# A change to a kernel

A Trainium2 kernel in raw Bass. Each change is traced through the code before it is run; then its result is given, and at the end why.

## The inputs

From the reference program:

~~~python
kernel_name = 'mk_early_fusion_d1_tok_img1024_r4_94bd29'
~~~

The reference program's inputs, by name, type and shape:

~~~text
x: float32 [32, 3, 96, 96]
txt: float32 [32, 32, 256]
L0_tok_W: float32 [256, 768]
L0_tok_b: float32 [256]
L0_tok_pos_embd: float32 [1, 36, 256]
L0_attn_Wqkv: float32 [768, 256]
L0_attn_Wg: float32 [16, 256]
L0_attn_bg: float32 [16]
L0_attn_Wb: float32 [16, 256]
L0_attn_bb: float32 [16]
L0_attn_Wout: float32 [256, 256]
L0_ffn_router_w: float32 [256, 8]
L0_ffn_w1: float32 [8, 256, 256]
L0_ffn_w2: float32 [8, 256, 256]
L0_ffn_shared_gate_up: float32 [256, 512]
L0_ffn_shared_down: float32 [256, 256]
L0_ffn_shared_gate_w: float32 [256, 1]
~~~

## The kernel

This version passes the check below. Parts that the changes do not touch are left out, as marked.

~~~python
from contextlib import ExitStack
import concourse.bass as bass
from concourse import mybir
F32 = mybir.dt.float32
U32 = mybir.dt.uint32
ALU = mybir.AluOpType
ACT = mybir.ActivationFunctionType
AX = mybir.AxisListType
P = 128
B = 32
D = 256
KD = D // P
H, DH = 16, 16
PATCHES, TXT = 36, 32
T = PATCHES + TXT
STEPS = P // B
TILES = T // STEPS
PATCH_TILES = PATCHES // STEPS
PD = 768
KP = PD // P
HG = 4
GH = H // HG
GW = GH * DH
GC = 3 * GW + 2 * GH
E = 8
F = 256
EPS_LN = 1e-5
EPS_N2 = 1e-24
BANK = 512
MOVES = 16 * 4
assert STEPS == HG == 4
def fused_block(nc, patches, txt, w_patch, patch_bias, w_qkvg, gate_bias, w_out, w_router, w_up, w_down,
                w_shared_up, w_shared_down, selector, identity, out):
    with ExitStack() as ctx:
        def sb(name, shape, dt=F32):
            return ctx.enter_context(nc.sbuf_tensor(name, shape, dt))
        def sem(name):
            return ctx.enter_context(nc.semaphore(name))
        wp = sb("wp", [P, KP, D])
        pbias = sb("pbias", [STEPS + 1, PATCH_TILES, D])
        sel = sb("sel", [STEPS + 1, P])
        wq = sb("wq", [P, KD, HG * GC])
        gbias = sb("gbias", [P, 2 * GH])
        wo = sb("wo", [P, KD, D])
        wr = sb("wr", [P, KD, E + 1])
        wu = sb("wu", [P, E, KD, F])
        wd = sb("wd", [P, E, KD, D])
        wsu = sb("wsu", [P, KD, 2 * F])
        wsd = sb("wsd", [P, KD, D])
        ident = sb("ident", [P, P])
        minus_half = sb("minus_half", [P, 2 * GH * STEPS])
        iota8 = sb("iota8", [P, E])
        xin = sb("xin", [P, 2, KP, P])
        h_all = sb("h_all", [P, TILES, D])
        xn = sb("xn", [P, D])
        xT = sb("xT", [P, KD, P])
        qkvg = sb("qkvg", [P, HG * GC])
        rin = sb("rin", [P, 2, STEPS, GC])
        sq = sb("sq", [P, STEPS, 2 * GW])
# ... lines 60 to 72 left out
        S = sb("S", [P, 2, GH, DH, DH])
# ... lines 74 to 113 left out
        acc = sb("acc", [P, 2, D])
        qkvg_dram = nc.dram_tensor("qkvg_dram", [2, P, HG * GC], F32).ap()
        o_dram = nc.dram_tensor("o_dram", [2, P, STEPS * GW], F32).ap()
        bank = [ctx.enter_context(nc.psum_tensor(f"bank{i}", [P, BANK], F32)) for i in range(5)]
        oq = ctx.enter_context(nc.psum_tensor("oq", [P, STEPS, GH * DH], F32))
        decayed = ctx.enter_context(nc.psum_tensor("decayed", [P, GH, DH, DH], F32))
        ld_patch, ld_attn, ld_txt, ld_router, ld_up, ld_down, ld_shared = (
            sem(n) for n in ("ld_patch", "ld_attn", "ld_txt", "ld_router", "ld_up", "ld_down", "ld_shared"))
        xin_in, rin_in, otok_in, acc_free, qkvg_out, o_out = (
            [sem(f"{n}{k}") for k in range(2)]
            for n in ("xin_in", "rin_in", "otok_in", "acc_free", "qkvg_out", "o_out"))
        const_ready = sem("const_ready")
        pe_h, pe_xT, pe_qkv, pe_oT, pe_wout, pe_x2T, pe_router, pe_up, pe_gu, pe_down, pe_oq = (
            sem(n) for n in ("pe_h", "pe_xT", "pe_qkv", "pe_oT", "pe_wout", "pe_x2T", "pe_router", "pe_up", "pe_gu",
                             "pe_down", "pe_oq"))
        act_h, act_xT, act_qkv, act_oT, act_x2T, act_hs, act_sg, act_sq, act_gt, act_t9, act_decay, act_xn, act_x2n = (
            sem(n) for n in ("act_h", "act_xT", "act_qkv", "act_oT", "act_x2T", "act_hs", "act_sg", "act_sq",
                             "act_gt", "act_t9", "act_decay", "act_xn", "act_x2n"))
        pool_rstd1, pool_rstd2, pool_inv, pool_qprod, pool_folded, pool_prep, pool_o2 = (
            sem(n) for n in ("pool_rstd1", "pool_rstd2", "pool_inv", "pool_qprod", "pool_folded", "pool_prep",
                             "pool_o2"))
        (dve_st1, dve_st2, dve_h1, dve_gz, dve_n2, dve_n2c, dve_gates, dve_kqr, dve_kq, dve_prod, dve_rsum,
         dve_u, dve_outer, dve_state, dve_o1, dve_o, dve_logits, dve_z9, dve_route, dve_comb, dve_acc,
         dve_gu, dve_gsum) = (
            sem(n) for n in ("dve_st1", "dve_st2", "dve_h1", "dve_gz", "dve_n2", "dve_n2c", "dve_gates", "dve_kqr",
                             "dve_kq", "dve_prod", "dve_rsum", "dve_u", "dve_outer", "dve_state", "dve_o1", "dve_o",
                             "dve_logits", "dve_z9", "dve_route", "dve_comb", "dve_acc", "dve_gu", "dve_gsum"))
        block = ctx.enter_context(nc.Block())
        def stages(i):
            return {"A": 0 <= i + 2 < TILES, "patch": 0 <= i + 2 < PATCH_TILES, "B": 0 <= i + 1 < TILES,
                    "R": 0 <= i < TILES, "O": 0 <= i - 1 < TILES, "M": 0 <= i - 2 < TILES}
        FIRST, LAST = -2, TILES + 1
        def run(eng, body):
            def peeled(first, last):
                for i in range(first, last):
                    body(i, i % 2, stages(i), lambda off: (i + off) // 2)
            def pairs(first, last):
                with eng.Fori(0, (last - first) // 2) as pair:
                    for n in range(2):
                        c = first + n
                        body(pair * 2 + c, c % 2, stages(c), lambda off: pair + (c + off) // 2)
            peeled(FIRST, 3)
            pairs(3, PATCH_TILES - 2)
            pairs(PATCH_TILES - 2, TILES - 2)
            peeled(TILES - 2, LAST + 1)
        bank_order = [
            [("x2T", "M", -2, act_x2T, 1, 1), ("router", "M", -2, dve_logits, 1, 1), ("xT", "A", 2, act_xT, 1, 1),
             ("oT", "O", -1, act_oT, 1, 1), ("qkv1", "A", 2, act_qkv, 2, 2), ("gu", "M", -2, dve_gu, 1, 1)],
            [("up2", "M", -2, act_hs, 4, 3), ("up3", "M", -2, act_hs, 4, 4), ("down2", "M", -2, dve_acc, 5, 3),
             ("downS", "M", -2, dve_acc, 5, 5)],
            [("up0", "M", -2, act_hs, 4, 1), ("wout", "O", -1, dve_h1, 1, 1), ("qkv0", "A", 2, act_qkv, 2, 1)],
            [("h", "patch", 2, act_h, 1, 1), ("up1", "M", -2, act_hs, 4, 2), ("down1", "M", -2, dve_acc, 5, 2)],
            [("down0", "M", -2, dve_acc, 5, 1), ("down3", "M", -2, dve_acc, 5, 4)],
        ]
        bank_of = {group[0]: n for n, order in enumerate(bank_order) for group in order}
        def take(pe, name, i, st, before):
            for b, order in enumerate(bank_order):
                names = [g[0] for g in order]
                if name in names:
                    at = names.index(name)
                    back = [(g, 0, st) for g in reversed(order[:at])] + [(g, -1, before) for g in reversed(order)]
                    for (_, stage, off, s, per, nth), turn, live in back:
                        if live[stage]:
                            pe.wait_ge(s, (i + (off + turn)) * per + nth)
                            break
                    return bank[b]
        @block.sync
        def _(sp):
            sp.dma_start(wp[:], w_patch).then_inc(ld_patch, 16)
            sp.dma_start(pbias[:], patch_bias).then_inc(ld_patch, 16)
            sp.dma_start(sel[:], selector).then_inc(ld_patch, 16)
            sp.dma_start(xin[:, 0], patches[0]).then_inc(xin_in[0], 16)
            sp.dma_start(ident[:], identity).then_inc(ld_attn, 16)
            sp.dma_start(wq[:], w_qkvg).then_inc(ld_attn, 16)
            sp.dma_start(gbias[:], gate_bias).then_inc(ld_attn, 16)
            sp.dma_start(wo[:], w_out).then_inc(ld_attn, 16)
            sp.dma_start(wr[:], w_router).then_inc(ld_router, 16)
            sp.dma_start(wu[:], w_up).then_inc(ld_up, 16)
            sp.dma_start(wd[:], w_down).then_inc(ld_down, 16)
            sp.dma_start(wsu[:], w_shared_up).then_inc(ld_shared, 16)
            sp.dma_start(wsd[:], w_shared_down).then_inc(ld_shared, 16)
            sp.dma_start(h_all[:, PATCH_TILES:TILES], txt).then_inc(ld_txt, 16)
            def body(i, par, st, half):
                if st["O"]:
                    sp.wait_ge(dve_o, i)
                    sp.dma_start(o_dram[1 - par], og[:]).then_inc(o_out[1 - par], 16)
                    sp.wait_ge(o_out[1 - par], (half(-1) + 1) * 16)
                    for s in range(STEPS):
                        sp.dma_start(otok[s * B:(s + 1) * B],
                                     o_dram[1 - par, :, s * GW:(s + 1) * GW].rearrange("(g b) c -> b g c", g=HG))\
                          .then_inc(otok_in[1 - par], 16)
                if st["patch"]:
                    if not isinstance(i, int) or i > FIRST:
                        sp.wait_ge(pe_h, i + 2)
                    sp.dma_start(xin[:, 1 - par], patches[i + 3]).then_inc(xin_in[1 - par], 16)
                if st["A"]:
                    sp.wait_ge(act_qkv, (i + 3) * 2)
                    sp.dma_start(qkvg_dram[par], qkvg[:]).then_inc(qkvg_out[par], 16)
                if st["A"]:
                    if not isinstance(i, int) or i >= 0:
                        sp.wait_ge(pool_qprod, (i + 1) * STEPS)
                    sp.wait_ge(qkvg_out[par], (half(2) + 1) * 16)
                    for g in range(HG):
                        sp.dma_start(rin[g * B:(g + 1) * B, par],
                                     qkvg_dram[par, :, g * GC:(g + 1) * GC].rearrange("(s b) c -> b s c", s=STEPS))\
                          .then_inc(rin_in[par], 16)
                if st["M"]:
                    sp.wait_ge(dve_acc, (i - 1) * 5)
                    sp.dma_start(out[i - 2], acc[:, par]).then_inc(acc_free[par], 16)
            run(sp, body)
            for k in range(2):
                sp.wait_ge(acc_free[k], 16 + 16 * ((TILES + 1 - k) // 2))
        @block.tensor
        def _(pe):
            def matmuls(dst, pairs, done=None):
                for n, (l, r) in enumerate(pairs):
                    mm = pe.matmul(dst, l, r, start=(n == 0), stop=(n == len(pairs) - 1))
                if done is not None:
                    mm.then_inc(done, 1)
            def body(i, par, st, half):
                before = stages(i - 1) if isinstance(i, int) else st
                first = isinstance(i, int) and i == FIRST
                def up(k):
                    dst = take(pe, f"up{k}", i, st, before)
                    if isinstance(i, int) and i == 2:
                        pe.wait_ge(ld_up, 16)
                    for e in range(2):
                        for f in range(KD):
                            c = (e * KD + f) * P
                            matmuls(dst[:, c:c + P],
                                    [(wu[:, 2 * k + e, d, f * P:(f + 1) * P], x2T[:, par, d, :]) for d in range(KD)],
                                    pe_up if (e, f) == (1, KD - 1) else None)
                def down(k):
                    dst = take(pe, f"down{k}", i, st, before)
                    if isinstance(i, int) and i == 2:
                        pe.wait_ge(ld_down, 16)
                    pe.wait_ge(act_hs, (i - 2) * 4 + k + 1)
                    for e in range(2):
                        matmuls(dst[:, e * D:(e + 1) * D],
                                [(hs[:, k, e, f, :], wd[:, 2 * k + e, f, :]) for f in range(KD)],
                                pe_down if e else None)
                def turned(name, s, src):
                    dst = take(pe, name, i, st, before)
                    for d in range(KD):
                        tr = pe.transpose(dst[:, d * P:(d + 1) * P], src[:, d * P:(d + 1) * P], ident[:])
                    tr.then_inc(s, 1)
                def read_out(tile, pair):
                    pe.wait_ge(pool_folded, tile * STEPS + 2 * pair + 2)
                    if pair == 0 and (not isinstance(i, int) or i >= 1):
                        pe.wait_ge(dve_o1, tile)
                    matmuls(oq[:, 2 * pair:2 * pair + 2, :].rearrange("p s c -> p (s c)"),
                            [(ident[:], folded[:, pair].rearrange("p s c j -> p (s c) j")[:, :, j])
                             for j in range(DH // 2)], pe_oq)
                if st["M"]:
                    pe.wait_ge(act_x2n, i - 1)
                    turned("x2T", pe_x2T, x2n)
                    dst = take(pe, "router", i, st, before)
                    if isinstance(i, int) and i == 2:
                        pe.wait_ge(ld_router, 16)
                    pe.wait_ge(act_x2T, i - 1)
                    matmuls(dst[:, 0:E + 1], [(x2T[:, par, d, :], wr[:, d, :]) for d in range(KD)], pe_router)
                if st["patch"]:
                    dst = take(pe, "h", i, st, before)
                    if first:
                        pe.wait_ge(ld_patch, 48)
                    pe.wait_ge(xin_in[par], (half(2) + 1) * 16)
                    pe.matmul(dst[:, 0:D], sel[:], pbias[:, i + 2, :], start=True, stop=False)
                    for d in range(KP):
                        mm = pe.matmul(dst[:, 0:D], xin[:, par, d, :], wp[:, d, :], start=False, stop=(d == KP - 1))
                    mm.then_inc(pe_h, 1)
                if st["M"]:
                    up(0)
                    up(1)
                if st["O"]:
                    read_out(i - 1, 1)
                if st["M"]:
                    down(0)
                    up(2)
                    down(1)
                if st["A"]:
                    if first:
                        pe.wait_ge(ld_attn, 64)
                    pe.wait_ge(act_xn, i + 3)
                    turned("xT", pe_xT, xn)
                if st["O"]:
                    pe.wait_ge(otok_in[1 - par], (half(-1) + 1) * MOVES)
                    turned("oT", pe_oT, otok)
                if st["M"]:
                    up(3)
                if st["O"]:
                    dst = take(pe, "wout", i, st, before)
                    pe.wait_ge(act_oT, i)
                    matmuls(dst[:, 0:D], [(oT[:, d, :], wo[:, d, :]) for d in range(KD)], pe_wout)
                if st["R"]:
                    read_out(i, 0)
                if st["A"]:
                    pe.wait_ge(act_xT, i + 3)
                    cols = HG * GC // 2
                    for n in range(2):
                        dst = take(pe, f"qkv{n}", i, st, before)
                        matmuls(dst[:, 0:cols], [(xT[:, d, :], wq[:, d, n * cols:(n + 1) * cols]) for d in range(KD)],
                                pe_qkv)
                if st["M"]:
                    down(2)
                    dst = take(pe, "gu", i, st, before)
                    if isinstance(i, int) and i == 2:
                        pe.wait_ge(ld_shared, 32)
                    for f in range(2 * KD):
                        matmuls(dst[:, f * P:(f + 1) * P],
                                [(wsu[:, d, f * P:(f + 1) * P], x2T[:, par, d, :]) for d in range(KD)],
                                pe_gu if f == 2 * KD - 1 else None)
                    down(3)
                    dst = take(pe, "downS", i, st, before)
                    pe.wait_ge(dve_gu, i - 1)
                    matmuls(dst[:, 0:D], [(hsh[:, f, :], wsd[:, f, :]) for f in range(KD)], pe_down)
            run(pe, body)
        @block.scalar
        def _(act):
            act.preload_act_table_set("silu_and_others")
            def body(i, par, st, half):
                def decay(s):
                    act.wait_ge(dve_state, i * STEPS + s + 1)
                    if s == 0:
                        act.wait_ge(dve_gates, i + 1)
                    for g in range(GH):
                        act.activation(decayed[:, g], S[:, (s + 1) % 2, g], ACT.Copy,
                                       scale=gates[:, par, s, 0, g:g + 1]).then_inc(act_decay, 1)
                def hidden(k):
                    act.wait_ge(pe_up, (i - 2) * 4 + k + 1)
                    if not isinstance(i, int) or i >= 3:
                        act.wait_ge(pe_down, (i - 3) * 5 + k + 1)
                    act.activation(hs[:, k].rearrange("p e f t -> p (e f t)"), bank[bank_of[f"up{k}"]][:], ACT.Silu)\
                       .then_inc(act_hs, 1)
                def evacuate(name, dst, waited, count, done):
                    act.wait_ge(waited, count)
                    act.activation(dst, bank[bank_of[name]][:, 0:D], ACT.Copy).then_inc(done, 1)
                def normalised(which, dst, src, ready, count, done):
                    act.wait_ge(ready, count)
                    if which == 0:
                        act.activation(carried[:], shift[:, 0], ACT.Copy)
                    act.activation(dst, src, ACT.Identity, bias=shift[:, which], scale=rstd[:, which]).then_inc(done, 1)
                if st["M"]:
                    evacuate("x2T", x2T[:, par].rearrange("p d t -> p (d t)"), pe_x2T, i - 1, act_x2T)
                if st["patch"]:
                    evacuate("h", h_all[:, i + 2, :], pe_h, i + 3, act_h)
                if st["M"]:
                    hidden(0)
                    hidden(1)
                if st["R"]:
                    decay(0)
                if st["B"]:
                    act.wait_ge(rin_in[1 - par], (half(1) + 1) * MOVES)
                    if not isinstance(i, int) or i >= 0:
                        act.wait_ge(dve_n2, i + 1)
                    act.activation(sq[:], rin[:, 1 - par, :, 0:2 * GW], ACT.Square).then_inc(act_sq, 1)
                if st["M"]:
                    act.wait_ge(dve_z9, (i - 1) * 2)
                    act.activation(t9[:], z9[:], ACT.Tanh, scale=0.5).then_inc(act_t9, 1)
                    hidden(2)
                if st["A"]:
                    if not isinstance(i, int) or i > FIRST:
                        act.wait_ge(pe_xT, i + 2)
                    normalised(0, xn[:], h_all[:, i + 2, :], pool_rstd1, (i + 3) * 2, act_xn)
                if st["R"]:
                    decay(1)
                if st["A"]:
                    evacuate("xT", xT[:].rearrange("p d t -> p (d t)"), pe_xT, i + 3, act_xT)
                if st["O"]:
                    evacuate("oT", oT[:].rearrange("p d t -> p (d t)"), pe_oT, i, act_oT)
                if st["B"]:
                    act.wait_ge(dve_gz, i + 2)
                    act.activation(gt[:], gz[:], ACT.Tanh, scale=0.5).then_inc(act_gt, 1)
                if st["M"]:
                    hidden(3)
                if st["R"]:
                    decay(2)
                if st["A"]:
                    cols = HG * GC // 2
                    for n in range(2):
                        act.wait_ge(pe_qkv, (i + 2) * 2 + n + 1)
                        if n == 0 and (not isinstance(i, int) or i > FIRST):
                            act.wait_ge(qkvg_out[1 - par], (half(1) + 1) * 16)
                        act.activation(qkvg[:, n * cols:(n + 1) * cols], bank[bank_of[f"qkv{n}"]][:, 0:cols],
                                       ACT.Copy).then_inc(act_qkv, 1)
                if st["M"]:
                    act.wait_ge(pe_gu, i - 1)
                    if not isinstance(i, int) or i >= 3:
                        act.wait_ge(dve_gu, i - 2)
                    act.activation(sg[:].rearrange("p f t -> p (f t)"), bank[bank_of["gu"]][:, 0:F], ACT.Silu)\
                       .then_inc(act_sg, 1)
                if st["O"]:
                    if not isinstance(i, int) or i >= 2:
                        act.wait_ge(pe_x2T, i - 1)
                    normalised(1, x2n[:], h1[:, 1 - par], pool_rstd2, i * 2, act_x2n)
                if st["R"]:
                    decay(3)
            run(act, body)
        @block.gpsimd
        def _(pool):
            PREP = 6
            pool.memset(minus_half[:], -0.5).then_inc(const_ready, 1)
            pool.iota(topi[:], pattern=[[1, 8]], base=0, channel_multiplier=0).then_inc(const_ready, 1)
            pool.wait_ge(const_ready, 2)
            pool.tensor_copy(iota8[:], topi[:]).then_inc(const_ready, 1)
            pool.wait_ge(const_ready, 3)
            def body(i, par, st, half):
                def read_out(s):
                    at = i * STEPS + s
                    pool.wait_ge(dve_state, at + 1)
                    if not isinstance(i, int) or at >= 1:
                        pool.wait_ge(pool_folded, at)
                    q = rin[:, par, s, 0:GW].rearrange("p (h d) -> p h d", h=GH)
                    pool.tensor_tensor(qprod[:], S[:, (s + 1) % 2], q.unsqueeze(2).to_broadcast([P, GH, DH, DH]),
                                       ALU.mult).then_inc(pool_qprod, 1)
                    qrows = qprod[:].rearrange("p h r d -> p (h r) d")
                    pool.wait_ge(pool_qprod, at + 1)
                    if not isinstance(i, int) or i >= 1:
                        pool.wait_ge(pe_oq, i * 2 - 1 + s // 2)
                    pool.tensor_tensor(folded[:, s // 2, s % 2], qrows[:, :, 0:DH // 2], qrows[:, :, DH // 2:DH], ALU.add)\
                        .then_inc(pool_folded, 1)
                def deviation(which, s, tile, stats):
                    pool.wait_ge(stats, (tile + 1) * 4)
                    if not isinstance(i, int) or tile >= 1:
                        pool.wait_ge((act_xn, act_x2n)[which], tile)
                    pool.tensor_tensor(rstd[:, which], veps[:, which], minus_half[:, 0:1], ALU.pow).then_inc(s, 1)
                    pool.wait_ge(s, tile * 2 + 1)
                    pool.tensor_tensor(shift[:, which], mneg[:, which], rstd[:, which], ALU.mult).then_inc(s, 1)
                def heads(ap):
                    return ap.rearrange("p s (h d) -> p s h d", h=GH)
                def over_width(ap):
                    return ap.unsqueeze(3).to_broadcast([P, STEPS, GH, DH])
                def norms():
                    pool.wait_ge(dve_n2c, i + 2)
                    if not isinstance(i, int) or i >= 0:
                        pool.wait_ge(dve_kq, i + 1)
                    pool.tensor_tensor(inv[:].rearrange("p s k h -> p (s k h)"),
                                       n2c[:].rearrange("p s k h -> p (s k h)"), minus_half[:],
                                       ALU.pow).then_inc(pool_inv, 1)
# ... lines 452 to 492 left out
        def _(dve):
            PREP, ROUTE = 6, 12
            dve.memset(S[:, 1], 0.0).then_inc(dve_state, 1)
            for k in range(2):
                dve.memset(acc[:, k], 0.0).then_inc(acc_free[k], 16)
            dve.wait_ge(const_ready, 3)
            def body(i, par, st, half):
                inner = not isinstance(i, int)
                def moments(which, src, s, tile):
                    dve.bn_stats(stat[:, which], src).then_inc(s, 1)
                def mean_and_variance(which, s, tile, used):
                    dve.wait_ge(s, tile * 4 + 1)
                    if inner or tile >= 1:
                        dve.wait_ge(used, tile * 2)
                    dve.memset(carrier[:], 0.0)
                    dve.bn_aggr(mv[:, which], stat[:, which]).then_inc(s, 1)
                def variance_plus_epsilon(which, s, tile):
                    dve.wait_ge(s, tile * 4 + 2)
                    dve.tensor_scalar(veps[:, which], mv[:, which, 1:2], EPS_LN, None, ALU.add).then_inc(s, 1)
                    dve.tensor_scalar(mneg[:, which], mv[:, which, 0:1], -1.0, None, ALU.mult).then_inc(s, 1)
                def residual():
                    dve.wait_ge(pe_wout, i)
                    dve.tensor_tensor(h1[:, 1 - par], bank[bank_of["wout"]][:, 0:D], h_all[:, i - 1, :], ALU.add)\
                       .then_inc(dve_h1, 1)
                def norm_1_moments():
                    if st["patch"]:
                        dve.wait_ge(act_h, i + 3)
                    else:
                        dve.wait_ge(ld_txt, 16)
                    moments(0, h_all[:, i + 2, :], dve_st1, i + 2)
                def norm_1_mean():
                    mean_and_variance(0, dve_st1, i + 2, pool_rstd1)
                def norm_1_epsilon():
                    variance_plus_epsilon(0, dve_st1, i + 2)
                def norm_2_moments():
                    dve.wait_ge(dve_h1, i)
                    moments(1, h1[:, 1 - par], dve_st2, i - 1)
                def norm_2_mean():
                    mean_and_variance(1, dve_st2, i - 1, pool_rstd2)
                def norm_2_epsilon():
                    variance_plus_epsilon(1, dve_st2, i - 1)
                def add_expert(n):
                    k, e = n // 2, n % 2
                    if e == 0:
                        dve.wait_ge(pe_down, (i - 2) * 5 + k + 1)
                        if k == 0:
                            dve.wait_ge(dve_comb, i - 1)
                            dve.wait_ge(acc_free[par], (half(-2) + 1) * 16)
                        else:
                            dve.wait_ge(dve_acc, (i - 2) * 5 + k)
                    else:
                        dve.wait_ge(dve_gsum, (i - 2) * 4 + k + 1)
                    dve.scalar_tensor_tensor(acc[:, par],
                                             bank[bank_of[f"down{k}" if k < 4 else "downS"]][:, e * D:(e + 1) * D],
                                             comb[:, par, n:n + 1], h1[:, par] if n == 0 else acc[:, par],
                                             ALU.mult, ALU.add).then_inc(dve_gsum if e == 0 and k < 4 else dve_acc, 1)
                def gated_up():
                    dve.wait_ge(act_sg, i - 1)
                    if inner or i >= 3:
                        dve.wait_ge(pe_down, (i - 2) * 5)
                    dve.tensor_tensor(hsh[:].rearrange("p f t -> p (f t)"), bank[bank_of["gu"]][:, F:2 * F],
                                      sg[:].rearrange("p f t -> p (f t)"), ALU.mult).then_inc(dve_gu, 1)
                def gate_inputs():
                    dve.wait_ge(rin_in[1 - par], (half(1) + 1) * MOVES)
                    if not inner and i == -1:
                        dve.wait_ge(ld_attn, 64)
                    dve.tensor_tensor(gz[:], rin[:, 1 - par, :, 3 * GW:GC],
                                      gbias[:].unsqueeze(1).to_broadcast([P, STEPS, 2 * GH]), ALU.add)\
                       .then_inc(dve_gz, 1)
                def norms_squared():
                    dve.wait_ge(act_sq, i + 2)
                    dve.tensor_reduce(n2[:].rearrange("p s k h -> p s (k h)"),
                                      sq[:].rearrange("p s (m d) -> p s m d", d=DH), AX.X, ALU.add).then_inc(dve_n2, 1)
                def norms_guarded():
                    dve.wait_ge(dve_n2, i + 2)
                    dve.tensor_scalar(n2c[:], n2[:], EPS_N2, None, ALU.max).then_inc(dve_n2c, 1)
                def gate_values():
                    dve.wait_ge(act_gt, i + 2)
                    dve.tensor_scalar(gates[:, 1 - par].rearrange("p s k h -> p s (k h)"), gt[:], 0.5, 0.5, ALU.mult,
                                      ALU.add).then_inc(dve_gates, 1)
                def kq_sum():
                    dve.wait_ge(pool_prep, (i + 1) * PREP + 5)
                    dve.tensor_reduce(kqr[:], pq[:], AX.X, ALU.add).then_inc(dve_kqr, 1)
                def kq_scaled():
                    dve.wait_ge(dve_kqr, i + 2)
                    dve.tensor_tensor(kq[:, 1 - par], kqr[:], inv[:, :, 0, :], ALU.mult).then_inc(dve_kq, 1)
# ... lines 579 to 609 left out
                def head_states():
                    dve.wait_ge(pe_oq, i * 2)
                    dve.tensor_tensor(o1[:].rearrange("p s (h d) -> p s h d", h=GH),
                                      oq[:].rearrange("p s (h d) -> p s h d", h=GH),
                                      ia[:, 1 - par, :, 0, :].unsqueeze(3).to_broadcast([P, STEPS, GH, DH]), ALU.mult)\
                       .then_inc(dve_o1, 1)
                def head_outputs():
                    dve.wait_ge(dve_o1, i)
                    dve.wait_ge(pool_o2, i)
                    if inner or i >= 2:
                        dve.wait_ge(o_out[par], (half(-2) + 1) * 16)
                        dve.wait_ge(pe_oT, i - 1)
                    dve.tensor_tensor(og[:], o1[:], o2[:], ALU.add).then_inc(dve_o, 1)
                at = (i - 2) * ROUTE
                def logits():
                    dve.wait_ge(pe_router, i - 1)
                    dve.tensor_copy(lg[:], bank[bank_of["router"]][:, 0:E + 1]).then_inc(dve_logits, 1)
                def largest():
                    dve.wait_ge(dve_logits, i - 1)
                    dve.tensor_copy(z9[:, E:E + 1], lg[:, E:E + 1]).then_inc(dve_z9, 1)
                    dve.max(top8[:], lg[:, 0:E]).then_inc(dve_route, 1)
                def less_largest():
                    dve.wait_ge(dve_route, at + 1)
                    dve.tensor_scalar(z9[:, 0:E], lg[:, 0:E], top8[:, 0:1], None, ALU.subtract).then_inc(dve_z9, 1)
                def places():
                    dve.max_index(topi[:], top8[:], lg[:, 0:E]).then_inc(dve_route, 1)
                def places_float():
                    dve.wait_ge(dve_route, at + 2)
                    dve.tensor_copy(topf[:], topi[:]).then_inc(dve_route, 1)
                def first_chosen():
                    dve.wait_ge(dve_route, at + 3)
                    dve.tensor_scalar(mask1[:], iota8[:], topf[:, 0:1], None, ALU.is_equal).then_inc(dve_route, 1)
                def both_chosen():
                    dve.wait_ge(dve_route, at + 4)
                    dve.scalar_tensor_tensor(mask2[:], iota8[:], topf[:, 1:2], mask1[:], ALU.is_equal, ALU.add)\
                       .then_inc(dve_route, 1)
                def exp_parts():
                    dve.wait_ge(act_t9, i - 1)
                    dve.tensor_scalar(den[:], t9[:, 0:E], -1.0, 1.0, ALU.mult, ALU.add).then_inc(dve_route, 1)
                    dve.tensor_scalar(num[:], t9[:, 0:E], 1.0, None, ALU.add).then_inc(dve_route, 1)
                    dve.tensor_scalar(comb[:, par, E:E + 1], t9[:, E:E + 1], 0.5, 0.5, ALU.mult, ALU.add)\
                       .then_inc(dve_route, 1)
                def exp_denominator():
                    dve.wait_ge(dve_route, at + 8)
                    dve.reciprocal(rden[:], den[:]).then_inc(dve_route, 1)
                def exps():
                    dve.wait_ge(dve_route, at + 9)
                    dve.tensor_tensor(ex[:], num[:], rden[:], ALU.mult).then_inc(dve_route, 1)
                def exp_sum():
                    dve.wait_ge(dve_route, at + 10)
                    dve.tensor_reduce(esum[:], ex[:], AX.X, ALU.add).then_inc(dve_route, 1)
                def over_sum():
                    dve.wait_ge(dve_route, at + 11)
                    dve.reciprocal(rsm[:], esum[:]).then_inc(dve_route, 1)
                def weights():
                    dve.wait_ge(dve_route, at + 12)
                    dve.scalar_tensor_tensor(comb[:, par, 0:E], ex[:], rsm[:], mask2[:], ALU.mult, ALU.mult)\
                       .then_inc(dve_comb, 1)
                def expert(n):
                    return ("M", lambda: add_expert(n))
# ... lines 670 to 691 left out
                for s in range(STEPS):
                    turn = iter(plan[s])
                    def fill():
                        for stage, part in next(turn):
                            if st[stage]:
                                part()
                    if st["R"]:
                        step(s, fill)
                    else:
                        for _ in plan[s]:
                            fill()
            run(dve, body)
def kernel(x, txt, L0_tok_W, L0_tok_b, L0_tok_pos_embd, L0_attn_Wqkv, L0_attn_Wg, L0_attn_bg, L0_attn_Wb, L0_attn_bb,
           L0_attn_Wout, L0_ffn_router_w, L0_ffn_w1, L0_ffn_w2, L0_ffn_shared_gate_up, L0_ffn_shared_down,
           L0_ffn_shared_gate_w):
    import numpy as np
    import concourse.bacc as bacc
    from concourse.bass_utils import run_bass_kernel_spmd
    def a(v):
        return np.asarray(v)
    def blocked(w):
        return a(w).reshape(-1, P, w.shape[-1]).transpose(1, 0, 2)
    side = int(PATCHES ** 0.5)
    px = x.shape[-1] // side
    patches = a(x).reshape(B, 3, side, px, side, px).transpose(2, 4, 1, 3, 5, 0)
    patches = patches.reshape(PATCH_TILES, STEPS, KP, P, B).transpose(0, 3, 2, 1, 4)
    text = a(txt).transpose(1, 0, 2).reshape(TILES - PATCH_TILES, P, D).transpose(1, 0, 2)
    pos = a(L0_tok_pos_embd).reshape(PATCH_TILES, STEPS, D).transpose(1, 0, 2)
    bias = np.broadcast_to(a(L0_tok_b), (1, PATCH_TILES, D))
    qkv = a(L0_attn_Wqkv).reshape(3, HG, GW, D)
    gates = np.stack([a(L0_attn_Wg), a(L0_attn_Wb)]).reshape(2, HG, GH, D)
    w_qkvg = np.concatenate([np.concatenate([*qkv[:, g], *gates[:, g]]) for g in range(HG)]).T
    gate_bias = np.concatenate([a(L0_attn_bg).reshape(HG, GH), a(L0_attn_bb).reshape(HG, GH)], axis=1)
    selector = np.concatenate([np.repeat(np.eye(STEPS), B, axis=1), np.ones((1, P))]).astype(np.float32)
    ins = {
        "patches": np.concatenate([patches, patches[-1:]]).reshape(PATCH_TILES + 1, P, KP, P),
        "txt": text,
        "w_patch": blocked(a(L0_tok_W).T),
        "patch_bias": np.concatenate([pos, bias]),
        "w_qkvg": blocked(w_qkvg),
        "gate_bias": np.repeat(gate_bias, B, axis=0),
        "w_out": blocked(a(L0_attn_Wout).T),
        "w_router": blocked(np.concatenate([a(L0_ffn_router_w), a(L0_ffn_shared_gate_w)], axis=1)),
        "w_up": a(L0_ffn_w1).reshape(E, KD, P, F).transpose(2, 0, 1, 3),
        "w_down": a(L0_ffn_w2).reshape(E, KD, P, D).transpose(2, 0, 1, 3),
        "w_shared_up": blocked(L0_ffn_shared_gate_up),
        "w_shared_down": blocked(L0_ffn_shared_down),
        "selector": selector,
        "identity": np.eye(P, dtype=np.float32),
    }
    ins = {k: np.ascontiguousarray(v) for k, v in ins.items()}
    nc = bacc.Bacc("TRN2", target_bir_lowering=False, num_devices=1)
    aps = {k: nc.dram_tensor(k, v.shape, F32, kind="ExternalInput").ap() for k, v in ins.items()}
    out = nc.dram_tensor("out", (TILES, P, D), F32, kind="ExternalOutput").ap()
    fused_block(nc, out=out, **aps)
    got = run_bass_kernel_spmd(nc, [ins], core_ids=[0]).results[0]["out"]
    return got.reshape(T, B, D).transpose(1, 0, 2)
~~~

## The check

Each version is built for the chip and then run in the instruction-level simulator with its race detector on. The run must end, and the outputs must be finite and agree with the reference within bounds. A version can fail by a data race, a semaphore race, a deadlock, NaN or inf, wrong values, a read of memory that it has not written, or a refusal by the build. The simulator fills memory that was never written with NaN and refuses most reads of bytes that still belong to an earlier tile. The race detector takes semaphore waits and drains, with what follows from them, as order. Queue order serves between TensorE's matmuls and transposes, except in the row-tile case below; on another engine it does not order a compute instruction's write after an earlier compute instruction's read, whatever the distance. It also counts as data races, when nothing orders them, two engines on one PSUM bank and 32-partition quadrant, reads included; two matmuls from different row tiles of one tiling mode into one bank and quadrant; and two Pool instructions in which different Q7 cores both read or both write the same 16 partitions, the cores being counted from each operand's start partition. A wait on an engine's compute instruction covers its earlier compute instructions. Most reads of SBUF or PSUM bytes last written under another tensor's name are refused, padding included.

## Change 1, to the kernel above

~~~diff
--- before.py
+++ after.py
@@ -27,6 +27,8 @@
 EPS_LN = 1e-5
 EPS_N2 = 1e-24
 BANK = 512
+XIN = 3
+PROJECTED = {-2: [1, 2], -1: [3], 0: [4, 5], 1: [6, 7, 8]}
 MOVES = 16 * 4
 assert STEPS == HG == 4
 def fused_block(nc, patches, txt, w_patch, patch_bias, w_qkvg, gate_bias, w_out, w_router, w_up, w_down,
@@ -50,7 +52,7 @@
         ident = sb("ident", [P, P])
         minus_half = sb("minus_half", [P, 2 * GH * STEPS])
         iota8 = sb("iota8", [P, E])
-        xin = sb("xin", [P, 2, KP, P])
+        xin = sb("xin", [P, XIN, KP, P])
         h_all = sb("h_all", [P, TILES, D])
         xn = sb("xn", [P, D])
         xT = sb("xT", [P, KD, P])
@@ -117,11 +119,12 @@
         bank = [ctx.enter_context(nc.psum_tensor(f"bank{i}", [P, BANK], F32)) for i in range(5)]
         oq = ctx.enter_context(nc.psum_tensor("oq", [P, STEPS, GH * DH], F32))
         decayed = ctx.enter_context(nc.psum_tensor("decayed", [P, GH, DH, DH], F32))
-        ld_patch, ld_attn, ld_txt, ld_router, ld_up, ld_down, ld_shared = (
-            sem(n) for n in ("ld_patch", "ld_attn", "ld_txt", "ld_router", "ld_up", "ld_down", "ld_shared"))
-        xin_in, rin_in, otok_in, acc_free, qkvg_out, o_out = (
+        ld_patch, ld_attn, ld_out, ld_txt, ld_router, ld_up, ld_down, ld_shared = (
+            sem(n) for n in ("ld_patch", "ld_attn", "ld_out", "ld_txt", "ld_router", "ld_up", "ld_down", "ld_shared"))
+        rin_in, otok_in, acc_free, qkvg_out, o_out = (
             [sem(f"{n}{k}") for k in range(2)]
-            for n in ("xin_in", "rin_in", "otok_in", "acc_free", "qkvg_out", "o_out"))
+            for n in ("rin_in", "otok_in", "acc_free", "qkvg_out", "o_out"))
+        xin_in = [sem(f"xin_in{k}") for k in range(XIN)]
         const_ready = sem("const_ready")
         pe_h, pe_xT, pe_qkv, pe_oT, pe_wout, pe_x2T, pe_router, pe_up, pe_gu, pe_down, pe_oq = (
             sem(n) for n in ("pe_h", "pe_xT", "pe_qkv", "pe_oT", "pe_wout", "pe_x2T", "pe_router", "pe_up", "pe_gu",
@@ -140,7 +143,7 @@
                              "dve_logits", "dve_z9", "dve_route", "dve_comb", "dve_acc", "dve_gu", "dve_gsum"))
         block = ctx.enter_context(nc.Block())
         def stages(i):
-            return {"A": 0 <= i + 2 < TILES, "patch": 0 <= i + 2 < PATCH_TILES, "B": 0 <= i + 1 < TILES,
+            return {"A": 0 <= i + 2 < TILES, "B": 0 <= i + 1 < TILES,
                     "R": 0 <= i < TILES, "O": 0 <= i - 1 < TILES, "M": 0 <= i - 2 < TILES}
         FIRST, LAST = -2, TILES + 1
         def run(eng, body):
@@ -153,8 +156,7 @@
                         c = first + n
                         body(pair * 2 + c, c % 2, stages(c), lambda off: pair + (c + off) // 2)
             peeled(FIRST, 3)
-            pairs(3, PATCH_TILES - 2)
-            pairs(PATCH_TILES - 2, TILES - 2)
+            pairs(3, TILES - 2)
             peeled(TILES - 2, LAST + 1)
         bank_order = [
             [("x2T", "M", -2, act_x2T, 1, 1), ("router", "M", -2, dve_logits, 1, 1), ("xT", "A", 2, act_xT, 1, 1),
@@ -162,9 +164,10 @@
             [("up2", "M", -2, act_hs, 4, 3), ("up3", "M", -2, act_hs, 4, 4), ("down2", "M", -2, dve_acc, 5, 3),
              ("downS", "M", -2, dve_acc, 5, 5)],
             [("up0", "M", -2, act_hs, 4, 1), ("wout", "O", -1, dve_h1, 1, 1), ("qkv0", "A", 2, act_qkv, 2, 1)],
-            [("h", "patch", 2, act_h, 1, 1), ("up1", "M", -2, act_hs, 4, 2), ("down1", "M", -2, dve_acc, 5, 2)],
+            [("up1", "M", -2, act_hs, 4, 2), ("down1", "M", -2, dve_acc, 5, 2)],
             [("down0", "M", -2, dve_acc, 5, 1), ("down3", "M", -2, dve_acc, 5, 4)],
         ]
+        h_banks = [bank[1], bank[4]]
         bank_of = {group[0]: n for n, order in enumerate(bank_order) for group in order}
         def take(pe, name, i, st, before):
             for b, order in enumerate(bank_order):
@@ -179,20 +182,15 @@
                     return bank[b]
         @block.sync
         def _(sp):
+            sp.dma_start(sel[:], selector).then_inc(ld_patch, 16)
+            sp.dma_start(pbias[:], patch_bias).then_inc(ld_patch, 16)
+            sp.dma_start(xin[:, 0], patches[0]).then_inc(xin_in[0], 16)
             sp.dma_start(wp[:], w_patch).then_inc(ld_patch, 16)
-            sp.dma_start(pbias[:], patch_bias).then_inc(ld_patch, 16)
-            sp.dma_start(sel[:], selector).then_inc(ld_patch, 16)
-            sp.dma_start(xin[:, 0], patches[0]).then_inc(xin_in[0], 16)
             sp.dma_start(ident[:], identity).then_inc(ld_attn, 16)
             sp.dma_start(wq[:], w_qkvg).then_inc(ld_attn, 16)
             sp.dma_start(gbias[:], gate_bias).then_inc(ld_attn, 16)
-            sp.dma_start(wo[:], w_out).then_inc(ld_attn, 16)
-            sp.dma_start(wr[:], w_router).then_inc(ld_router, 16)
-            sp.dma_start(wu[:], w_up).then_inc(ld_up, 16)
-            sp.dma_start(wd[:], w_down).then_inc(ld_down, 16)
-            sp.dma_start(wsu[:], w_shared_up).then_inc(ld_shared, 16)
-            sp.dma_start(wsd[:], w_shared_down).then_inc(ld_shared, 16)
-            sp.dma_start(h_all[:, PATCH_TILES:TILES], txt).then_inc(ld_txt, 16)
+            for tile in range(1, XIN):
+                sp.dma_start(xin[:, tile], patches[tile]).then_inc(xin_in[tile], 16)
             def body(i, par, st, half):
                 if st["O"]:
                     sp.wait_ge(dve_o, i)
@@ -202,10 +200,6 @@
                         sp.dma_start(otok[s * B:(s + 1) * B],
                                      o_dram[1 - par, :, s * GW:(s + 1) * GW].rearrange("(g b) c -> b g c", g=HG))\
                           .then_inc(otok_in[1 - par], 16)
-                if st["patch"]:
-                    if not isinstance(i, int) or i > FIRST:
-                        sp.wait_ge(pe_h, i + 2)
-                    sp.dma_start(xin[:, 1 - par], patches[i + 3]).then_inc(xin_in[1 - par], 16)
                 if st["A"]:
                     sp.wait_ge(act_qkv, (i + 3) * 2)
                     sp.dma_start(qkvg_dram[par], qkvg[:]).then_inc(qkvg_out[par], 16)
@@ -230,6 +224,17 @@
                     mm = pe.matmul(dst, l, r, start=(n == 0), stop=(n == len(pairs) - 1))
                 if done is not None:
                     mm.then_inc(done, 1)
+            def project(tile):
+                if tile >= 2:
+                    pe.wait_ge(act_h, tile - 1)
+                pe.wait_ge(xin_in[tile % XIN], (tile // XIN + 1) * 16)
+                dst = h_banks[tile % 2][:, 0:D]
+                pe.matmul(dst, sel[:], pbias[:, tile, :], start=True, stop=False)
+                for d in range(KP):
+                    mm = pe.matmul(dst, xin[:, tile % XIN, d, :], wp[:, d, :], start=False, stop=(d == KP - 1))
+                mm.then_inc(pe_h, 1)
+            pe.wait_ge(ld_patch, 48)
+            project(0)
             def body(i, par, st, half):
                 before = stages(i - 1) if isinstance(i, int) else st
                 first = isinstance(i, int) and i == FIRST
@@ -267,24 +272,19 @@
                 if st["M"]:
                     pe.wait_ge(act_x2n, i - 1)
                     turned("x2T", pe_x2T, x2n)
+                    if isinstance(i, int) and i == 2:
+                        pe.wait_ge(act_h, PATCH_TILES)
                     dst = take(pe, "router", i, st, before)
                     if isinstance(i, int) and i == 2:
                         pe.wait_ge(ld_router, 16)
                     pe.wait_ge(act_x2T, i - 1)
                     matmuls(dst[:, 0:E + 1], [(x2T[:, par, d, :], wr[:, d, :]) for d in range(KD)], pe_router)
-                if st["patch"]:
-                    dst = take(pe, "h", i, st, before)
-                    if first:
-                        pe.wait_ge(ld_patch, 48)
-                    pe.wait_ge(xin_in[par], (half(2) + 1) * 16)
-                    pe.matmul(dst[:, 0:D], sel[:], pbias[:, i + 2, :], start=True, stop=False)
-                    for d in range(KP):
-                        mm = pe.matmul(dst[:, 0:D], xin[:, par, d, :], wp[:, d, :], start=False, stop=(d == KP - 1))
-                    mm.then_inc(pe_h, 1)
+                if isinstance(i, int) and i == TILES:
+                    read_out(i - 1, 1)
                 if st["M"]:
                     up(0)
                     up(1)
-                if st["O"]:
+                if st["O"] and not (isinstance(i, int) and i == TILES):
                     read_out(i - 1, 1)
                 if st["M"]:
                     down(0)
@@ -292,7 +292,7 @@
                     down(1)
                 if st["A"]:
                     if first:
-                        pe.wait_ge(ld_attn, 64)
+                        pe.wait_ge(ld_attn, 48)
                     pe.wait_ge(act_xn, i + 3)
                     turned("xT", pe_xT, xn)
                 if st["O"]:
@@ -303,6 +303,8 @@
                 if st["O"]:
                     dst = take(pe, "wout", i, st, before)
                     pe.wait_ge(act_oT, i)
+                    if isinstance(i, int) and i == 1:
+                        pe.wait_ge(ld_out, 16)
                     matmuls(dst[:, 0:D], [(oT[:, d, :], wo[:, d, :]) for d in range(KD)], pe_wout)
                 if st["R"]:
                     read_out(i, 0)
@@ -326,10 +328,16 @@
                     dst = take(pe, "downS", i, st, before)
                     pe.wait_ge(dve_gu, i - 1)
                     matmuls(dst[:, 0:D], [(hsh[:, f, :], wsd[:, f, :]) for f in range(KD)], pe_down)
+                for tile in PROJECTED.get(i, []) if isinstance(i, int) else []:
+                    project(tile)
             run(pe, body)
         @block.scalar
         def _(act):
             act.preload_act_table_set("silu_and_others")
+            def project(tile):
+                act.wait_ge(pe_h, tile + 1)
+                act.activation(h_all[:, tile, :], h_banks[tile % 2][:, 0:D], ACT.Copy).then_inc(act_h, 1)
+            project(0)
             def body(i, par, st, half):
                 def decay(s):
                     act.wait_ge(dve_state, i * STEPS + s + 1)
@@ -354,8 +362,6 @@
                     act.activation(dst, src, ACT.Identity, bias=shift[:, which], scale=rstd[:, which]).then_inc(done, 1)
                 if st["M"]:
                     evacuate("x2T", x2T[:, par].rearrange("p d t -> p (d t)"), pe_x2T, i - 1, act_x2T)
-                if st["patch"]:
-                    evacuate("h", h_all[:, i + 2, :], pe_h, i + 3, act_h)
                 if st["M"]:
                     hidden(0)
                     hidden(1)
@@ -407,6 +413,8 @@
                     normalised(1, x2n[:], h1[:, 1 - par], pool_rstd2, i * 2, act_x2n)
                 if st["R"]:
                     decay(3)
+                for tile in PROJECTED.get(i, []) if isinstance(i, int) else []:
+                    project(tile)
             run(act, body)
         @block.gpsimd
         def _(pool):
@@ -515,9 +523,10 @@
                     dve.tensor_tensor(h1[:, 1 - par], bank[bank_of["wout"]][:, 0:D], h_all[:, i - 1, :], ALU.add)\
                        .then_inc(dve_h1, 1)
                 def norm_1_moments():
-                    if st["patch"]:
+                    if not inner and i < 2:
                         dve.wait_ge(act_h, i + 3)
-                    else:
+                    if not inner and i == 2:
+                        dve.wait_ge(act_h, PATCH_TILES)
                         dve.wait_ge(ld_txt, 16)
                     moments(0, h_all[:, i + 2, :], dve_st1, i + 2)
                 def norm_1_mean():
@@ -555,7 +564,7 @@
                 def gate_inputs():
                     dve.wait_ge(rin_in[1 - par], (half(1) + 1) * MOVES)
                     if not inner and i == -1:
-                        dve.wait_ge(ld_attn, 64)
+                        dve.wait_ge(ld_attn, 48)
                     dve.tensor_tensor(gz[:], rin[:, 1 - par, :, 3 * GW:GC],
                                       gbias[:].unsqueeze(1).to_broadcast([P, STEPS, 2 * GH]), ALU.add)\
                        .then_inc(dve_gz, 1)
@@ -724,7 +733,7 @@
     gate_bias = np.concatenate([a(L0_attn_bg).reshape(HG, GH), a(L0_attn_bb).reshape(HG, GH)], axis=1)
     selector = np.concatenate([np.repeat(np.eye(STEPS), B, axis=1), np.ones((1, P))]).astype(np.float32)
     ins = {
-        "patches": np.concatenate([patches, patches[-1:]]).reshape(PATCH_TILES + 1, P, KP, P),
+        "patches": patches.reshape(PATCH_TILES, P, KP, P),
         "txt": text,
         "w_patch": blocked(a(L0_tok_W).T),
         "patch_bias": np.concatenate([pos, bias]),
~~~

### Trace

1. Hunks in order.
- Constants: `XIN = 3`, and `PROJECTED = {-2: [1, 2], -1: [3], 0: [4, 5], 1: [6, 7, 8]}`.
- `xin` goes from two slots to `XIN` slots.
- Semaphores: `ld_out` is new; `xin_in` becomes three semaphores.
- `stages` loses "patch"; `run` merges two `pairs` loops into `pairs(3, TILES - 2)`.
- `bank_order` loses "h" from bank 3; `h_banks = [bank[1], bank[4]]`.
- Sync preamble: loads reordered; those of `wo`, `wr`, `wu`, `wd`, `wsu`, `wsd` and `txt` removed; `xin` slots 1 and 2 loaded.
- Sync body: the patch reload is removed.
- TensorE: `project(tile)` added, called for tile 0 before the loop and for others at the end of bodies; the "h" block removed; waits on `act_h`, `ld_attn` 48 and `ld_out` changed or added; `read_out` moved at `i == TILES`.
- ScalarE: matching `project`; the `evacuate("h", ...)` call removed.
- VectorE: waits on `act_h`, `ld_txt` and `ld_attn` changed.
- Host: `patches` has no extra tile.

2. Loop sizes. `STEPS` is 4, `TILES` is 68 / 4 = 17, `PATCH_TILES` is 9. `PROJECTED` plus the initial call covers tiles 0 to 8, nine in all. The merged `pairs(3, 15)` runs (15 - 3) // 2 = 6 trips of two bodies, i = 3 to 14, then `peeled(15, 19)`. No index is lost, so the loop change is sound.

3. Space. `xin` grows by 6 * 128 * 4 = 3072 bytes per partition. Declarations are partly left out, so no total can be formed.

4. Does `ld_patch` 48 still mean selector, bias and `wp`? Three DMAs raise it by 16 each: `sel`, `pbias`, `wp`. The Trainium skill's DMA page says only the full increment shows that data has landed; 48 is reached only when all three have finished. `ld_attn` likewise has `ident`, `wq` and `gbias`, which total 48, matching both new waits. These close.

5. Tile 0. The TensorE instruction stream waits `ld_patch` 48 and `xin_in[0]` >= (0 // 3 + 1) * 16 = 16. The load `xin[:, 0]` supplies 16. It writes bank 1, columns 0 to 255, and raises `pe_h` to 1. ScalarE waits `pe_h` 1, copies to `h_all[:, 0]` and raises `act_h` to 1. VectorE at i = -2 waits `act_h` >= 1. This is closed.

6. Body i = -2, end. `project(1)`: no `act_h` wait, `xin_in[1]` >= 16 supplied by the preamble, bank 4. `project(2)`: `act_h` >= 1, `xin_in[2]` >= 16, supplied; bank 1, whose tile 0 was already evacuated. Could ScalarE be copying bank 1 while TensorE writes it? The `act_h` >= 1 wait covers the only earlier copy of that bank. The A-stage work between uses banks 0 and 2, through "xT", "qkv1" and "qkv0". No bank conflict here. On ScalarE the tile 1 and 2 copies come after `normalised` and the qkv copies, which need only tile 0, so there is no circular wait.

7. Body i = -1, end: `project(3)`. The wait `pe.wait_ge(act_h, tile - 1)` asks for 2, met once tile 1 is copied. Next is `pe.wait_ge(xin_in[tile % XIN], (tile // XIN + 1) * 16)`: `xin_in[0]` >= (1 + 1) * 16 = 32. Who supplies the second 16? The preamble gives `xin_in[0]` one increment, from `xin[:, 0]`. The loop `for tile in range(1, XIN)` raises `xin_in[1]` and `xin_in[2]` only. The former body reload `sp.dma_start(xin[:, 1 - par], patches[i + 3])` is deleted, and no replacement appears in the sync body, in `project` or in the ScalarE or VectorE hunks. `xin_in[0]` stays at 16.

8. Could a left-out line supply it? The omitted ranges are untouched by the change, as the hunk offsets agree with the printed additions and deletions. The passing version's only printed issues on `xin_in` were the preamble and the deleted reload. A firmer test uses a name that did not exist before: `ld_out`. An untouched line cannot name it. The added lines mention it in the declaration and in `pe.wait_ge(ld_out, 16)` at i = 1; no added line increments it. So even if `project(3)` somehow passed, the TensorE stream would stop at "wout" in body i = 1.

9. The other deleted loads. `wr`, `wu`, `wd`, `wsu`, `wsd` and the text rows of `h_all` have no printed DMA any more, while the waits `ld_router` 16, `ld_up` 16, `ld_down` 16, `ld_shared` 32 and `ld_txt` 16 remain. They sit at i = 2, later than the stop of step 7. Those waits guard the printed first uses, so an unwritten read does not come before a stop.

10. How does the rest end? With TensorE held, `pe_h` stays at 3. ScalarE's tile 3 `project` waits `pe_h` >= 4 for ever. In body i = 0 ScalarE also needs `pe_xT` for a third tile. Sync in body 0 needs `act_qkv` >= 6, and stops. The block cannot finish.

11. Could another fault be met earlier? Before the stop, tiles 0 to 2 use distinct `xin` slots, so nothing overwrites a slot. VectorE at i = -1 waits `act_h` >= 2, and its input is ordered. ScalarE's preamble copy reads fp32 PSUM into SBUF, legal for that engine; the matmul output is 256 fp32 in one 2 KiB bank. The `selector` operands keep their five partitions. The extra two semaphores are a small number against the 256 on the core, of which some are reserved. Nothing printed gives a refusal or a race first.

12. Weighing. The starvation of `xin_in[0]` at `project(3)` is met first and holds on any schedule; `ld_out` at i = 1 is a second stop that no unseen line can relieve. Both are waits without increments, so the run should stop in the simulator rather than give values. The forecast is a hang.

Verdict before the run: it deadlocks (chance of passing: 2 in 100).

### Result

The version deadlocked.

~~~text
DeadlockException: Deadlock detected!
simulate(): machine quiescent with 42 timeline(s) still parked — deadlock:
  core 0 I-1288: parked on SemWait { wait: SyncWait { sync_type: semaphore, id: 122, ant_name: Some("pe_h"), wait_mode: sem_ge_imm, wait_value: Some(4), wait_reg: None }, receive_overhead_ns: 8 }
  core 0 I-1852: parked on SemWait { wait: SyncWait { sync_type: semaphore, id: 166, ant_name: Some("dve_state"), wait_mode: sem_ge_imm, wait_value: Some(2), wait_reg: None }, receive_overhead_ns: 8 }
  core 0 I-2311: parked on SemWait { wait: SyncWait { sync_type: semaphore, id: 143, ant_name: Some("act_decay"), wait_mode: sem_ge_imm, wait_value: Some(4), wait_reg: None }, receive_overhead_ns: 7 }
[cut]
~~~

## Trying a fix

Step 7 found this fault: `pe_h` parked on 4 is ScalarE's `project(3)`, because TensorE never gets `xin_in[0]` 32. Steps 8 and 9 add the missing weight and text loads. A repair must reload `xin` behind `pe_h` and restore those seven loads, `wo` raising `ld_out`.

~~~diff
--- before.py
+++ after.py
@@ -192,4 +192,16 @@
             for tile in range(1, XIN):
                 sp.dma_start(xin[:, tile], patches[tile]).then_inc(xin_in[tile], 16)
+            def refill(tile):
+                if tile + XIN < PATCH_TILES:
+                    sp.wait_ge(pe_h, tile + 1)
+                    sp.dma_start(xin[:, tile % XIN], patches[tile + XIN]).then_inc(xin_in[tile % XIN], 16)
+            refill(0)
+            sp.dma_start(wo[:], w_out).then_inc(ld_out, 16)
+            sp.dma_start(wr[:], w_router).then_inc(ld_router, 16)
+            sp.dma_start(wu[:], w_up).then_inc(ld_up, 16)
+            sp.dma_start(wd[:], w_down).then_inc(ld_down, 16)
+            sp.dma_start(wsu[:], w_shared_up).then_inc(ld_shared, 16)
+            sp.dma_start(wsd[:], w_shared_down).then_inc(ld_shared, 16)
+            sp.dma_start(h_all[:, PATCH_TILES:TILES], txt).then_inc(ld_txt, 16)
             def body(i, par, st, half):
                 if st["O"]:
@@ -215,4 +227,6 @@
                     sp.wait_ge(dve_acc, (i - 1) * 5)
                     sp.dma_start(out[i - 2], acc[:, par]).then_inc(acc_free[par], 16)
+                for tile in PROJECTED.get(i, []) if isinstance(i, int) else []:
+                    refill(tile)
             run(sp, body)
             for k in range(2):
~~~

Refills supply tiles 3 to 8, so each `xin_in` reaches 48. Each waits for the projection that last read its slot, which orders the overwrite and the next increment. The new `pe_h` waits could make a cycle, but every awaited projection needs only sync work issued earlier. Bank 1 is guarded by `act_h` 9 before its first expert use. Left-out lines and the moved `read_out` remain small risks, so a pass is likely. Chance of passing: 88 in 100.

The patched version passed the check.

The pass confirms that the refills and the seven restored loads end the starvation; the patched version was not run on a chip. The patch cures the fault. It gives up part of the change: the large loads stand in the sync preamble again, behind `refill(0)` and its `pe_h` wait, ahead of the first `qkvg` store. The sync bodies i = -2 to 0 were another place for them. No run tested either hunk alone.

## Why change 1 failed

The rule is in the code: a wait for at least a count needs increments that add up to that count, and a slot that is used again needs a new load behind its last reader. The Trainium skill's page on hangs names unsatisfiable semaphore waits as a usual cause, so a chip would hang too (not run). Before the change, the reload in every "patch" body and the preamble's weight and text loads supplied the counts that its waits asked for; `wo` then raised `ld_attn`.

The trace in hindsight. Step 7 decided it, and step 10 foresaw the wait that was printed.

Step 8 is false in "even if `project(3)` somehow passed, the TensorE stream would stop at "wout" in body i = 1". `project(4)`, at the end of body i = 0, needs `xin_in[1]` >= 32 and has 16, so it stops first. Step 12's "`ld_out` at i = 1 is a second stop" has the same gap; on the printed lines it is a later one.

The patched version supplies `ld_out` and the loads of step 9 in the sync preamble, and the refills by the end of body i = 0. The printed part of the message does not show TensorE's own wait, but the park on `pe_h` 4 and the pass with the refills fit a starved `xin_in[0]`. Step 3 could form no space total; the build got through to simulation.

To carry over. When a change moves or deletes DMA issues, list every wait on their semaphores and recount the increments that remain: here three slots were loaded once each, while `project(3)` needed a second load of slot 0.
